# A change to a kernel

A Trainium2 kernel in raw Bass. Each change is traced through the code before it is run; then its result is given, and at the end why.

## The inputs

The reference program's inputs, by name, type and shape:

~~~text
x: float32 [4, 512, 512]
fside_BxS2xS2_0: float32 [4, 512, 512]
ctx_1024: float32 [4, 512, 256]
L0_attn_w_qa: float32 [512, 384]
L0_attn_q_norm_w: float32 [384]
L0_attn_w_qb: float32 [384, 3072]
L0_attn_w_kva: float32 [512, 192]
L0_attn_kv_norm_w: float32 [128]
L0_attn_w_kvb: float32 [128, 4096]
L0_attn_w_o: float32 [2048, 512]
L0_ffn_router_w: float32 [8, 512]
L0_ffn_w1: float32 [8, 512, 128]
L0_ffn_w2: float32 [8, 128, 512]
L0_ffn_w3: float32 [8, 512, 128]
~~~

## The kernel

This version passes the check below. Parts that the changes do not touch are left out, as marked.

~~~python
import concourse.bass as bass
from concourse import mybir
from contextlib import ExitStack
import math
B, L, D = 4, 512, 512
P = 128
TB = L // P
NT = B * TB
DC = D // P
H, DN, DR, DV = 16, 128, 64, 128
QL, KVL = 384, 128
QC = QL // P
AW = QL + KVL + DR
NPAIR = B * H // 2
GH = 8
# ... lines 16 to 20 left out
def decoder_layer(nc, x, fside, ctxw, w_qa, q_norm_w, w_qb, w_kva, kv_norm_w, w_kvb, w_o,
# ... lines 22 to 30 left out
    x1_dram = nc.dram_tensor("x_after_attention", (B, L, D), fp32, kind="Internal").ap()
    with es:
# ... lines 33 to 37 left out
        banks = [es.enter_context(nc.psum_tensor(f"bank{i}", [P, 512], fp32)) for i in range(8)]
# ... lines 39 to 65 left out
        CT = take(2 * 2 * (QC + 1) * L, fp16)
        CN = take(2 * 2 * TB * KVL, fp16)
        KR = take(2 * 3 * L, fp16)
        OT = take(2 * 2 * GH * L, fp16)
        XA = take(TB * D)
        XT = take(D)
        QN = take(2 * 2 * L, fp16)
        QR = take(2 * 3 * L, fp16)
        RT1, RT2 = take(TB * 2 * DR), take(TB * 2 * DR)
        RH = take(TB * 2 * 2 * DR, fp16)
        RL = take(TB * 2 * DR, fp16)
        PF = take(2 * L)
        PH = take(2 * 2 * L, fp16)
        PT = take(2 * 2 * TB * L, fp16)
# ... lines 80 to 85 left out
        KN = take(3 * P, fp16)
# ... lines 87 to 124 left out
        cf_made, ch_hi, ch_lo, kr_own, kr_made, cn_made, ct_t, kr_t, ct_te, kr_te = (
            sem(n) for n in ("cf_made", "ch_hi", "ch_lo", "kr_own", "kr_made", "cn_made", "ct_t", "kr_t", "ct_te", "kr_te"))
# ... lines 127 to 131 left out
        r_mm, r_rot, r_sum, r_hi, r_split, r_th, r_tl, r_teh, r_tel = (
            sem(n) for n in ("r_mm", "r_rot", "r_sum", "r_hi", "r_split", "r_th", "r_tl", "r_teh", "r_tel"))
        y_mm, y_added, xa_in, xa_out = sem("y_mm"), sem("y_added"), sem("xa_in"), sem("xa_out")
        TRI = ((0, 0), (0, 1), (1, 0))
        S_BANKS, T_BANK, O_BANK, Y_BANK, Q_BANK, R_BANK, P_BANK = (0, 1), 2, 3, 4, 5, 6, 7
        bank16 = [b_[:, :].bitcast(fp16) for b_ in banks]
        bankb = [b_[:, :].bitcast(bf16) for b_ in banks]
        def part(t, rows, par, tile):
            v = t.rearrange("p (g a q) -> p g a q", g=2, a=rows)
            if isinstance(par, int):
                return v[:, par, :, tile * P:(tile + 1) * P]
            return v[:, bass.ds(par, 1), :, bass.ds(tile * P, P)].rearrange("p g a q -> p (g a) q")
        def part_cn(par, tile):
            v = CN.rearrange("p (g l t c) -> p g l t c", g=2, l=2, t=TB)
            if isinstance(par, int):
                return v[:, par, :, tile, :]
            return v[:, bass.ds(par, 1), :, bass.ds(tile, 1), :].rearrange("p g l t c -> p (g l) (t c)")
        def ct(par, hl, chunk, tok, n):
            return at(CT, par * (2 * 4 * L) + (hl * 4 + chunk) * L + tok, n)
        def cn(par, hl, tile):
            return at(CN, par * (2 * TB * P) + (hl * TB + tile) * P, P)
        def kr(par, kind, tok, n):
            return at(KR, par * (3 * L) + kind * L + tok, n)
# ... lines 155 to 160 left out
        def ot(gpar, hl, head, tok, n):
            return at(OT, gpar * (2 * GH * L) + head * L + (hl * GH) * L + tok, n)
        def qn(h, hl, tok, n):
            return QN[:, (h * 2 + hl) * L + tok:(h * 2 + hl) * L + tok + n]
        def qr(par, kind, tok, n):
            return QR[:, (par * 3 + kind) * L + tok:(par * 3 + kind) * L + tok + n]
        def pt(hp, hl, kt, q, n):
            o = ((hp * 2 + hl) * TB + kt) * L + q
            return PT[:, o:o + n]
        def walk(eng, pair):
# ... lines 171 to 180 stand in the diff
            with eng.Fori(12, 15) as d:
                for j in range(2):
# ... lines 183 to 191 stand in the diff
        W1B, W3B, W2B = (take(E * D, bf16) for _ in range(3))
        RT = take(DC * E)
        moe = place[0]
        WF = take(TB * D)
        WC = take(TB * INNER)
        NX = take(TB * D)
        XS = take(TB * D)
        HF = take(TB * D)
# ... lines 200 to 202 left out
        QXT, QWT = take(DC * L, bf16), take(DC * L, bf16)
# ... lines 204 to 243 left out
        def later_sync(sp):
# ... lines 245 to 263 left out
            with sp.Fori(1, B) as b:
# ... lines 265 to 268 left out
            with sp.Fori(0, NT) as n:
# ... lines 270 to 272 left out
        def later_pool(pool):
# ... lines 274 to 278 left out
            with pool.Fori(0, B) as b:
# ... lines 280 to 297 left out
            with pool.Fori(0, NT) as n:
# ... lines 299 to 302 left out
        def later_act(act):
            act.preload_act_table_set("silu_and_others")
            with act.Fori(0, B) as b:
                for wid, l in LIN:
                    c, li = wid // P, b * 2 + l
                    for kind, made, rounded in ((0, x_q, qx_r), (1, w_q, qw_r)):
                        for t in range(TB):
                            act.wait_ge(made, li * TB + t + 1)
                            s = (XS if kind == 0 else HF)[:, t * D:t * D + wid]
                            act.activation(QX[:, t * D:t * D + wid], s, ACT.Copy, bias=-ROUND).then_inc(rounded, 1)
                        tr, te, dst = ((x_t, x_te, QXT), (w_t, w_te, QWT))[kind]
                        for t in range(TB):
                            act.wait_ge(tr, li * TB + t + 1)
                            act.activation(dst.rearrange("p (c q) -> p c q", c=DC)[:, 0:c, t * P:(t + 1) * P],
                                           bankb[4 + t % 2][:, 0:wid].rearrange("p (c q) -> p c q", c=c),
                                           ACT.Copy).then_inc(te, 1)
# ... lines 319 to 323 left out
            def front(n):
                act.wait_ge(m_t, n + 1)
                act.activation(XT32, banks[0][:, :], ACT.Copy).then_inc(m_t32, 1)
# ... lines 327 to 331 left out
            def evac(n):
                act.wait_ge(m_ht, n + 1)
                act.activation(MHT, bankb[6], ACT.Copy).then_inc(m_hte, 1)
# ... lines 335 to 337 left out
            with act.Fori(1, NT - 1) as n:
# ... lines 339 to 344 left out
        def later_dve(dve):
# ... lines 346 to 355 left out
            with dve.Fori(0, B) as b:
                for t in range(TB):
# ... lines 358 to 365 left out
                    dve.tensor_scalar(NX[:, t * D:(t + 1) * D], X, qmv[:, 0:1], qrs, ALU.subtract, ALU.mult)\
# ... lines 367 to 429 left out
            def norm(n):
# ... lines 431 to 439 left out
                dve.tensor_scalar(MXT, xall(n), mmv[:, 0:1], mrs, ALU.subtract, ALU.mult).then_inc(m_norm, 1)
# ... lines 441 to 445 left out
            def route(n):
# ... lines 447 to 451 left out
                dve.tensor_tensor(DZ, MX[:, 1:2], MX[:, 0:1], ALU.subtract).then_inc(m_dz, 1)
# ... lines 453 to 486 left out
            with dve.Fori(1, NT - 1) as n:
# ... lines 488 to 495 left out
        def later_pe(pe):
            pe.wait_ge(late_const, 1)
            with pe.Fori(0, B) as b:
                for wid, l in LIN:
# ... lines 500 to 533 left out
                    for t in range(TB):
                        if t >= 2:
                            pe.wait_ge(l_out, li * TB + t - 1)
                        for q in range(c):
                            last = pe.matmul(banks[6 + t % 2][:, :], QXT[:, q * L + t * P:q * L + (t + 1) * P],
                                             QWT[:, q * L:(q + 1) * L], start=(q == 0), stop=(q == c - 1))
# ... lines 540 to 589 left out
            with pe.Fori(1, NT - 1) as n:
# ... lines 591 to 602 left out
        def _(sp):
# ... lines 604 to 615 left out
            def load_xt(n):
                if isinstance(n, int) and n == 0:
                    sp.wait_ge(hw_lo, H)
                    sp.wait_ge(hw_hi, H)
                    sp.wait_ge(hw_ql, H)
                    sp.wait_ge(hw_ol, H)
                    sp.wait_ge(wa_lo, 1)
                    sp.wait_ge(hw_o, H)
                else:
                    sp.wait_ge(xn_made, n)
                xf = x.rearrange("b l n -> (b l) n")
                src = xf[n * P:(n + 1) * P, :] if isinstance(n, int) else xf[bass.ds(n * P, P), :]
                sp.dma_start(XT, src).then_inc(xt_in, 16)
# ... lines 629 to 632 left out
            def store_xa(b):
                sp.wait_ge(y_added, 8 * b + 8)
                dst = x1_dram[b] if isinstance(b, int) else x1_dram[bass.ds(b, 1)].rearrange("a l n -> (a l) n")
                sp.dma_start(dst.rearrange("(t p) n -> p t n", p=P),
                             XA.rearrange("p (t n) -> p t n", t=TB)).then_inc(xa_out, 16)
                sp.wait_ge(xa_out, 16 * b + 16)
            load_xt(0)
            load_xa(0)
            with sp.Fori(1, TB) as n:
                load_xt(n)
            for d in range(4):
                load_xt(TB + d)
# ... lines 645 to 653 stand in the diff
            store_xa(3)
            later_sync(sp)
        @block.gpsimd
        def _(pool):
            pool.memset(half, -0.5).then_inc(const_made, 1)
            pool.memset(phalf, 0.5).then_inc(const_made, 1)
            pool.memset(eone, math.e).then_inc(const_made, 1)
            for t, fill in ((ident16, 1.0), (identb, 1.0), (identf, 1.0)):
# ... lines 662 to 678 left out
                pool.wait_ge(s_max, G + 1)
                pool.tensor_tensor(NB[:, g % 2:g % 2 + 1], NEGM[:, g % 2:g % 2 + 1], sc_exp, ALU.mult)\
                    .then_inc(s_bias, 1)
            def rope_sum(i):
                pool.wait_ge(r_rot, i + 1)
                pool.tensor_tensor(RT1, RT1, RT2, ALU.add).then_inc(r_sum, 1)
            def rope_split(i):
# ... lines 686 to 706 stand in the diff
            pool.wait_ge(hw_ol, H)
            pool.memset(KN[:, P + DR:2 * P + DR], 0.0).then_inc(const_made, 1)
            for n in range(TB):
                prep_rstd(n)
                prep_norm(n)
            rope_sum(0)
            rope_split(0)
# ... lines 714 to 716 left out
        def _(act):
            act.preload_act_table_set("exp_and_others")
            act.wait_ge(units, 1)
            act.activation(WA[:, 0:DC * AW], SA, ACT.Copy, scale=ainv[:, 0:1]).then_inc(wa_hi, 1)
            def split_head(h, hp):
# ... lines 722 to 728 left out
                act.activation(HB[:, hp * 768:hp * 768 + 384].rearrange("p (c n) -> p c n", c=QC),
                               src[:, :, 0:DN], ACT.Copy, scale=ainv[:, 1:2])
                R3 = WR[:, 0:QC * H * DR].rearrange("p (c n) -> p c n", c=QC)
                dst = R3[:, :, h * DR:(h + 1) * DR] if isinstance(h, int) else R3[:, :, bass.ds(h * DR, DR)]
                act.activation(dst, src[:, :, DN:DN + DR], ACT.Copy, scale=ainv[:, 1:2])
                for kv in range(2):
                    act.activation(HK[:, hp * 512 + kv * 256:hp * 512 + kv * 256 + P],
                                   at(SK, h * 256 + kv * P, P), ACT.Copy, scale=ainv[:, 2 + kv:3 + kv])
                act.activation(HO[:, hp * 1024:hp * 1024 + D], at(SO, h * D, D), ACT.Copy,
                               scale=ainv[:, 4:5]).then_inc(hw_hi, 1)
            def head_products(h):
                act.wait_ge(hw_t, 2 * h + 2)
                act.activation(HKT, bank16[1][:, 0:512], ACT.Copy).then_inc(hw_tek, 1)
                act.wait_ge(hw_q, h + 1)
                q3 = WQ[:, 0:QC * H * DN].rearrange("p (c n) -> p c n", c=QC)
                act.activation(q3[:, :, bass.ds(h * DN, DN)], banks[2][:, 0:384].rearrange("p (c n) -> p c n", c=QC),
                               ACT.Copy).then_inc(hw_qh, 1)
                act.wait_ge(hw_o, h + 1)
                act.activation(at(WO, h * D, D), banks[3][:, :], ACT.Copy).then_inc(hw_oh, 1)
            split_head(0, 0)
            split_head(1, 1)
            with act.Fori(0, H // 2 - 1) as hh:
# ... lines 751 to 753 left out
            with act.Fori(H // 2 - 1, H // 2) as hh:
                for hp in range(2):
                    head_products(hh * 2 + hp)
            def prep_hi(n):
                act.wait_ge(xn_made, n + 1)
                if not (isinstance(n, int) and n == 0):
                    act.wait_ge(xn_t, n)
                act.activation(XH[:, 0:D], XN, ACT.Copy).then_inc(xn_hi, 1)
            def prep_te(n):
                act.wait_ge(xn_t, n + 1)
                act.activation(XNT, bank16[P_BANK][:, :], ACT.Copy).then_inc(xn_te, 1)
            def prep_squares(n):
                act.wait_ge(qa_mm, n + 1)
                act.activation(square_out[:, 0:QL], banks[P_BANK][:, 0:QL], ACT.Square, accum_out=ssq[:, 0:1])
                act.wait_ge(kv_mm, n + 1)
                act.activation(square_out[:, QL:QL + KVL], banks[Y_BANK][:, 0:KVL], ACT.Square,
                               accum_out=ssq[:, 1:2]).then_inc(sq_done, 1)
            def prep_scale(n):
                act.wait_ge(srq_made, n + 1)
                if not (isinstance(n, int) and n == 0):
                    act.wait_ge(ch_lo, n)
                act.activation(CF[:, 0:QL], banks[P_BANK][:, 0:QL], ACT.Copy, scale=srq[:, 0:1])
                act.activation(CF[:, QL:QL + KVL], banks[Y_BANK][:, 0:KVL], ACT.Copy,
                               scale=srq[:, 1:2]).then_inc(cf_made, 1)
            def prep_cn(n, par, tile):
                act.wait_ge(ch_lo, n + 1)
                act.activation(part_cn(par, tile), CH.rearrange("p (l c) -> p l c", l=2)[:, :, QL:QL + KVL],
                               ACT.Copy).then_inc(cn_made, 1)
            def exps(G, g):
# ... lines 783 to 787 left out
                act.activation(PF[:, (g % 2) * L:(g % 2) * L + n], banks[S_BANKS[g % 2]][:, 0:n], ACT.Exp,
                               bias=NB[:, g % 2:g % 2 + 1], scale=sc_exp,
                               accum_out=SUM[:, g % 2:g % 2 + 1]).then_inc(s_exp, 1)
            def pt_evac(i, g):
# ... lines 792 to 797 left out
                src = bank16[T_BANK].rearrange("p (l k q) -> p l k q", l=2, k=TB)
                act.activation(dst[:, :, 0:k + 1, k * P:(k + 1) * P], src[:, :, 0:k + 1, :],
                               ACT.Copy).then_inc(pt_te, 1)
            def out_hi(Hd, gpar, slot):
                act.wait_ge(pv_mm, Hd + 1)
                act.activation(ot(gpar, 0, slot, 0, L), banks[O_BANK][:, :], ACT.Copy).then_inc(o_hi, 1)
            def qn_hi_(Hd, h):
                act.wait_ge(qn_mm, Hd + 1)
                act.activation(qn(h, 0, 0, L), banks[Q_BANK][:, :], ACT.Copy).then_inc(qn_hi, 1)
            def rope_hi(i):
                act.wait_ge(r_sum, i + 1)
# ... lines 809 to 847 stand in the diff
                prep_squares(n)
                prep_scale(n)
# ... lines 850 to 856 stand in the diff
            out_hi(2 * NPAIR - 1, 1, GH - 1)
            later_act(act)
        @block.vector
        def _(dve):
            n_set = [0]
            def own(ins):
                n_set[0] += 1
# ... lines 864 to 894 left out
            dve.scalar_tensor_tensor(out=WA[:, DC * AW:2 * DC * AW], in0=SA, scalar=ainv[:, 0:1],
                                     in1=WA[:, 0:DC * AW], op0=ALU.mult, op1=ALU.subtract).then_inc(wa_lo, 1)
            def split_head(h, hp):
# ... lines 898 to 902 left out
                dve.scalar_tensor_tensor(out=b2[:, 1], in0=src[:, :, 0:DN], scalar=ainv[:, 1:2],
                                         in1=b2[:, 0], op0=ALU.mult, op1=ALU.subtract)
# ... lines 905 to 907 left out
                dve.scalar_tensor_tensor(out=r3(1), in0=src[:, :, DN:DN + DR], scalar=ainv[:, 1:2],
                                         in1=r3(0), op0=ALU.mult, op1=ALU.subtract)
                for kv in range(2):
                    o = hp * 512 + kv * 256
                    dve.scalar_tensor_tensor(out=HK[:, o + P:o + 2 * P], in0=at(SK, h * 256 + kv * P, P),
                                             scalar=ainv[:, 2 + kv:3 + kv], in1=HK[:, o:o + P],
                                             op0=ALU.mult, op1=ALU.subtract)
                o = hp * 1024
                dve.scalar_tensor_tensor(out=HO[:, o + D:o + 2 * D], in0=at(SO, h * D, D), scalar=ainv[:, 4:5],
                                         in1=HO[:, o:o + D], op0=ALU.mult, op1=ALU.subtract).then_inc(hw_lo, 1)
            def head_products(h):
                dve.wait_ge(hw_t, 2 * h + 1)
                dve.tensor_copy(HBT, bank16[0][:, 0:768]).then_inc(hw_teb, 1)
# ... lines 921 to 923 left out
                dve.tensor_tensor(q3l[:, :, bass.ds(h * DN, DN)], banks[2][:, 0:384].rearrange("p (c n) -> p c n", c=QC),
                                  q3[:, :, bass.ds(h * DN, DN)], ALU.subtract).then_inc(hw_ql, 1)
                dve.wait_ge(hw_oh, h + 1)
                dve.tensor_tensor(at(WO, (H + h) * D, D), banks[3][:, :], at(WO, h * D, D),
                                  ALU.subtract).then_inc(hw_ol, 1)
            split_head(0, 0)
            split_head(1, 1)
            with dve.Fori(0, H // 2 - 1) as hh:
# ... lines 932 to 934 left out
            with dve.Fori(H // 2 - 1, H // 2) as hh:
                for hp in range(2):
                    head_products(hh * 2 + hp)
            def prep_ln(n):
                dve.wait_ge(xt_in, 16 * n + 16)
                dve.bn_stats(st6, XT).then_inc(ln_stat, 1)
                dve.wait_ge(ln_stat, n + 1)
                dve.memset(carry, 0.0)
                dve.bn_aggr(mv, st6).then_inc(ln_agg, 1)
                dve.wait_ge(ln_agg, n + 1)
                dve.tensor_scalar(veps, mv[:, 1:2], 1e-5, None, ALU.add).then_inc(ln_var, 1)
            def prep_xn(n):
                dve.wait_ge(ln_rstd, n + 1)
                dve.tensor_scalar(XN, XT, mv[:, 0:1], rstd, ALU.subtract, ALU.mult).then_inc(xn_made, 1)
            def prep_lo(n):
                dve.wait_ge(xn_hi, n + 1)
                dve.tensor_tensor(XH[:, D:2 * D], XN, XH[:, 0:D], ALU.subtract).then_inc(xn_lo, 1)
            def prep_var(n):
# ... lines 953 to 958 stand in the diff
                ps = banks[Y_BANK]
                dve.wait_ge(cf_made, n + 1)
                cos = at(ROPE, tile * 2 * DR, DR)
                sin0 = at(ROPE, (TB + tile) * 2 * DR, DR // 2)
                sin1 = at(ROPE, (TB + tile) * 2 * DR + DR // 2, DR // 2)
                if not (isinstance(n, int) and n == 0):
                    dve.wait_ge(kr_t, n)
# ... lines 966 to 973 left out
                dve.tensor_copy(KN[:, 0:DR], KF[:, DR:2 * DR])
                dve.tensor_copy(KN[:, P:P + DR], KF[:, DR:2 * DR])
                dve.tensor_copy(KN[:, 2 * P + DR:3 * P], KF[:, DR:2 * DR]).then_inc(kr_own, 1)
                dve.wait_ge(kr_own, 4 * n + 4)
                dve.tensor_tensor(KN[:, DR:P], KF[:, DR:2 * DR], KN[:, 0:DR], ALU.subtract).then_inc(kr_made, 1)
            def prep_split(n):
                dve.wait_ge(cf_made, n + 1)
                if not (isinstance(n, int) and n == 0):
                    dve.wait_ge(ct_t, n)
                    dve.wait_ge(cn_made, n)
                dve.tensor_copy(CH[:, 0:512], CF).then_inc(ch_hi, 1)
                dve.wait_ge(ch_hi, n + 1)
                dve.tensor_tensor(CH[:, 512:1024], CF, CH[:, 0:512], ALU.subtract).then_inc(ch_lo, 1)
            def prep_out(n, par, tile):
                dve.wait_ge(ct_t, n + 1)
# ... lines 989 to 995 stand in the diff
                dve.wait_ge(s_mm, G + 1)
                dve.tensor_reduce(NEGM[:, g % 2:g % 2 + 1], banks[S_BANKS[g % 2]][:, 0:n], AX.X, ALU.max,
                                  negate=True).then_inc(s_max, 1)
            def normalise(G, g):
                n, k = ((g & 3) + 1) * P, g % 2
                dve.wait_ge(s_exp, G + 1)
                dve.reciprocal(RC[:, k:k + 1], SUM[:, k:k + 1]).then_inc(s_rc, 1)
# ... lines 1003 to 1007 left out
                p = PF[:, k * L:k * L + n]
                hi, lo = PH[:, k * 1024:k * 1024 + n], PH[:, k * 1024 + L:k * 1024 + L + n]
                dve.tensor_scalar(hi, p, R4[:, k:k + 1], None, ALU.mult).then_inc(s_hi, 1)
                dve.wait_ge(s_hi, G + 1)
                dve.scalar_tensor_tensor(out=lo, in0=p, scalar=R4[:, k:k + 1], in1=hi, op0=ALU.mult,
                                         op1=ALU.subtract).then_inc(s_lo, 1)
            def out_lo(Hd, gpar, slot):
                dve.wait_ge(o_hi, Hd + 1)
                dve.tensor_tensor(ot(gpar, 1, slot, 0, L), banks[O_BANK][:, :], ot(gpar, 0, slot, 0, L),
                                  ALU.subtract).then_inc(o_lo, 1)
            def qn_lo_(Hd, h):
                dve.wait_ge(qn_hi, Hd + 1)
                dve.tensor_tensor(qn(h, 1, 0, L), banks[Q_BANK][:, :], qn(h, 0, 0, L), ALU.subtract).then_inc(qn_lo, 1)
            def rotate(i):
                dve.wait_ge(r_mm, i + 1)
                if not (isinstance(i, int) and i == 0):
                    dve.wait_ge(r_split, i)
                q, (c, s) = banks[R_BANK][:, :], (ROPE[:, 0:512], ROPE[:, 512:1024])
                dve.tensor_tensor(RT1, q, c, ALU.mult)
                q4 = q.rearrange("p (a k d) -> p a k d", k=2, d=DR // 2)
                s4 = s.rearrange("p (a k d) -> p a k d", k=2, d=DR // 2)
                t4 = RT2.rearrange("p (a k d) -> p a k d", k=2, d=DR // 2)
                dve.tensor_tensor(t4[:, :, 0, :], q4[:, :, 1, :], s4[:, :, 0, :], ALU.mult)
                dve.tensor_tensor(t4[:, :, 1, :], q4[:, :, 0, :], s4[:, :, 1, :], ALU.mult).then_inc(r_rot, 1)
            def rope_out_hi(i, par):
                dve.wait_ge(r_th, i + 1)
                dve.tensor_copy(QR[:, par * 1536:par * 1536 + 1024], bank16[R_BANK]).then_inc(r_teh, 1)
            def rope_out_lo(i, par):
                dve.wait_ge(r_tl, i + 1)
                dve.tensor_copy(QR[:, par * 1536 + 1024:(par + 1) * 1536],
                                bank16[P_BANK if par == 0 else Y_BANK][:, 0:L]).then_inc(r_tel, 1)
            def add_y(q):
                dve.wait_ge(y_mm, q + 1)
                dve.wait_ge(xa_in, 16 * (q >> 3) + 16)
                xa = at(XA, (q & 3) * D, D)
                dve.scalar_tensor_tensor(out=xa, in0=banks[Y_BANK][:, :], scalar=sc_y, in1=xa, op0=ALU.mult,
                                         op1=ALU.add).then_inc(y_added, 1)
# ... lines 1045 to 1091 stand in the diff
            rotate(0)
# ... lines 1093 to 1103 stand in the diff
        def _(pe):
            pe.wait_ge(const_made, 11)
            def head_weights(h, hp):
                pe.wait_ge(hw_lo, h + 1)
                if not (isinstance(h, int) and h == 0):
                    pe.wait_ge(hw_teb, h)
                    pe.wait_ge(hw_tek, h)
                for a in range(6):
                    last = pe.transpose(bank16[0][:, a * P:(a + 1) * P],
                                        HB[:, hp * 768 + a * P:hp * 768 + (a + 1) * P], ident16[:, :])
                last.then_inc(hw_t, 1)
                for a in range(4):
                    last = pe.transpose(bank16[1][:, a * P:(a + 1) * P],
# ... lines 1117 to 1134 left out
            with pe.Fori(1, H // 2) as hh:
                for hp in range(2):
                    head_weights(hh * 2 + hp, hp)
            def prep_t(n):
                pe.wait_ge(xn_lo, n + 1)
                for a in range(8):
                    last = pe.transpose(bank16[P_BANK][:, a * P:(a + 1) * P], XH[:, a * P:(a + 1) * P], ident16[:, :])
                last.then_inc(xn_t, 1)
            def prep_mm(n):
                pe.wait_ge(xn_te, n + 1)
                for lo, wid, bank, done in ((0, QL, P_BANK, qa_mm), (QL, KVL + DR, Y_BANK, kv_mm)):
                    k = 0
                    for c in range(DC):
                        for a, b in TRI:
                            w = (b * DC + c) * AW + lo
                            last = pe.matmul(banks[bank][:, 0:wid], XNT[:, (a * DC + c) * P:(a * DC + c + 1) * P],
# ... lines 1151 to 1167 stand in the diff
                    pe.wait_ge(r_teh, i)
                for t in range(TB):
                    k = 0
                    for c in range(QC):
                        for a, b in TRI:
                            last = pe.matmul(banks[R_BANK][:, t * P:(t + 1) * P], ct(bp, a, c, t * P, P),
                                             wr(b, c, i & 7), start=(k == 0), stop=(k == 3 * QC - 1))
# ... lines 1175 to 1187 stand in the diff
                for t in range(TB):
                    last = pe.transpose(bank[:, t * P:(t + 1) * P], RL[:, t * P:(t + 1) * P], ident16[:, :])
                last.then_inc(r_tl, 1)
            def nope_mm(i, h):
                bp, Hd = (i >> 3) & 1, 2 * i + h
                if not (isinstance(i, int) and i == 0 and h == 0):
                    pe.wait_ge(qn_lo, Hd)
                k = 0
                for c in range(QC):
                    for a, b in TRI:
                        last = pe.matmul(banks[Q_BANK][:, :], wq(a, c, (i & 7) * 2 + h), ct(bp, b, c, 0, L),
                                         start=(k == 0), stop=(k == 3 * QC - 1))
                        k += 1
                last.then_inc(qn_mm, 1)
            def scores(i, j, g):
# ... lines 1203 to 1206 left out
                if g == 0:
                    pe.wait_ge(r_teh, i + 1)
                    pe.wait_ge(r_tel, i + 1)
                    pe.wait_ge(kr_te, 4 * (i >> 3) + 4)
# ... lines 1211 to 1219 left out
            def probs_t(i, g):
# ... lines 1221 to 1224 left out
                for hl in range(2):
                    for kt in range(k + 1):
                        o = (g % 2) * 1024 + hl * L + kt * P
                        last = pe.transpose(bank16[T_BANK][:, (hl * 4 + kt) * P:(hl * 4 + kt + 1) * P], PH[:, o:o + P],
                                            ident16[:, :])
                last.then_inc(pt_t, 1)
            def values(i, h):
                Hd, bp = 2 * i + h, (i >> 3) & 1
                pe.wait_ge(pt_te, 4 * Hd + 4)
                pe.wait_ge(cn_made, 4 * (i >> 3) + 4)
                if not (isinstance(i, int) and i == 0 and h == 0):
                    pe.wait_ge(o_lo, Hd)
                for kt in range(TB):
                    for n, (a, b) in enumerate(TRI):
                        last = pe.matmul(banks[O_BANK][:, kt * P:L], cn(bp, a, kt), pt(h, b, kt, kt * P, L - kt * P),
                                         start=(kt == 0 and n == 0), stop=(kt == TB - 1 and n == 2))
                last.then_inc(pv_mm, 1)
            def project(q, heads, prep=None):
                gp = (q >> 2) & 1
                if heads[0] == 0:
                    pe.wait_ge(o_lo, 8 * (q >> 2) + 8)
# ... lines 1246 to 1252 stand in the diff
                                         start=(k == 0 and n == 0), stop=(k == GH - 1 and n == 2))
# ... lines 1254 to 1305 stand in the diff
                prep_t(n)
                if n:
                    pe.wait_ge(kr_te, n)
                prep_mm(n)
                prep_t2(n)
            rope_mm(0)
            pe.wait_ge(ct_te, TB)
# ... lines 1313 to 1323 stand in the diff
def rope_table():
    import numpy as np
    base, factor, orig = 10000.0, 16.0, 2048
    inv = (1.0 / base ** (np.arange(0, DR, 2, dtype=np.float32) / DR)).astype(np.float32)
    wavelen = 2.0 * np.pi / inv
    ramp = np.clip((orig / wavelen - 1.0) / 3.0, 0.0, 1.0).astype(np.float32)
    inv = (inv * (1.0 - ramp) + inv / factor * ramp).astype(np.float32)
    ang = np.outer(np.arange(L, dtype=np.float32), inv).astype(np.float32)
# ... lines 1332 to 1339 left out
def kernel(**inputs):
# ... lines 1341 to 1350 left out
    args.append(nc.dram_tensor("out_0", (B, L, D), _mybir.dt.float32, kind="ExternalOutput").ap())
# ... lines 1352 to 1354 left out
~~~

## The check

Each version is built for the chip and then run in the instruction-level simulator with its race detector on. The run must end, and the outputs must be finite and agree with the reference within bounds. A version can fail by a data race, a semaphore race, a deadlock, NaN or inf, wrong values, a read of memory that it has not written, or a refusal by the build. The simulator fills memory that was never written with NaN and refuses most reads of bytes that still belong to an earlier tile. The race detector takes semaphore waits and drains, with what follows from them, as order. Queue order serves between TensorE's matmuls and transposes, except in the row-tile case below; on another engine it does not order a compute instruction's write after an earlier compute instruction's read, whatever the distance. It also counts as data races, when nothing orders them, two engines on one PSUM bank and 32-partition quadrant, reads included; two matmuls from different row tiles of one tiling mode into one bank and quadrant; and two Pool instructions in which different Q7 cores both read or both write the same 16 partitions, the cores being counted from each operand's start partition. A wait on an engine's compute instruction covers its earlier compute instructions. Most reads of SBUF or PSUM bytes last written under another tensor's name are refused, padding included.

## Change 1, to the kernel above

~~~diff
--- before.py
+++ after.py
@@ -171,10 +171,10 @@
             def prep_of(d):
                 n = d + TB
                 return n, (n >> 2) & 1, n & 3
-            for d in range(2):
+            for d in range(3):
                 for j in range(2):
                     pair(2 * d + j, j, first=(d + j == 0), prep=prep_of(d))
-            with eng.Fori(2, 12) as d:
+            with eng.Fori(3, 12) as d:
                 prep = prep_of(d)
                 for j in range(2):
                     pair(d * 2 + j, j, prep=prep)
@@ -183,9 +183,11 @@
                     pair(d * 2 + j, j)
             for j in range(2):
                 pair(30 + j, j, last=(j == 1))
-        def projection_of(i, j, g):
-            q = {2: i - 5, 6: i - 4}.get(g) if j == 1 else None
-            return None if q is None or (isinstance(q, int) and q < 0) else q
+        PROJECT = {(0, 7): (4, range(0, 4)), (1, 0): (5, range(4, 6)), (1, 3): (5, range(6, 8)),
+                   (1, 5): (4, range(0, 1)), (1, 7): (4, range(1, 5)), (0, 0): (5, range(5, 8))}
+        ADD = {(1, 4): 5, (0, 1): 5}
+        def started(q):
+            return not (isinstance(q, int) and q < 0)
         place[0] = 0
         XALL = take(NT * D)
         W1S, W3S = take(E * D), take(E * D)
@@ -645,9 +647,9 @@
             with sp.Fori(1, 3) as b:
                 load_xt(4 * b + 4)
                 load_xt(4 * b + 5)
+                load_xt(4 * b + 6)
                 store_xa(b - 1)
                 load_xa(b)
-                load_xt(4 * b + 6)
                 load_xt(4 * b + 7)
             store_xa(2)
             load_xa(3)
@@ -686,21 +688,21 @@
                 pool.wait_ge(r_hi, i + 1)
                 v = RH.rearrange("p (a k d) -> p a k d", k=2, d=DR)
                 pool.tensor_tensor(RL.rearrange("p (a d) -> p a d", d=DR),
-                                   RT1.rearrange("p (a d) -> p a d", d=DR), v[:, :, 0, :], ALU.subtract)
-                pool.tensor_copy(v[:, :, 1, :], v[:, :, 0, :]).then_inc(r_split, 1)
+                                   RT1.rearrange("p (a d) -> p a d", d=DR), v[:, :, 0, :], ALU.subtract)\
+                    .then_inc(r_split, 1)
             def pair(i, j, first=False, last=False, prep=None):
                 for g in range(8):
                     bias(8 * i + g, g)
+                    if not last:
+                        if g == 3:
+                            rope_sum(i + 1)
+                        if g == 4:
+                            rope_split(i + 1)
                     if prep is not None and j == 0:
                         if g == 0:
                             prep_rstd(prep[0])
                         if g == 4:
                             prep_norm(prep[0])
-                    if not last:
-                        if g == 1:
-                            rope_sum(i + 1)
-                        if g == 2:
-                            rope_split(i + 1)
             pool.wait_ge(hw_lo, H)
             pool.wait_ge(hw_o, H)
             pool.wait_ge(hw_ql, H)
@@ -809,39 +811,40 @@
                 if not (isinstance(i, int) and i == 0):
                     act.wait_ge(r_tl, i)
                 v = RH.rearrange("p (a k d) -> p a k d", k=2, d=DR)
+                act.activation(v[:, :, 1, :], RT1.rearrange("p (a d) -> p a d", d=DR), ACT.Copy)
                 act.activation(v[:, :, 0, :], RT1.rearrange("p (a d) -> p a d", d=DR), ACT.Copy).then_inc(r_hi, 1)
             def pair(i, j, first=False, last=False, prep=None):
                 G = 8 * i
                 for g in range(8):
                     exps(G + g, g)
+                    if g == 2:
+                        qn_hi_(2 * i + 1, 1)
+                    if g == 5 and not first:
+                        Hd = 2 * i - 1
+                        out_hi(Hd, (Hd >> 3) & 1, Hd & 7)
+                    if g == 7:
+                        Hd = 2 * i
+                        out_hi(Hd, (Hd >> 3) & 1, Hd & 7)
+                    if not last:
+                        if g == 3:
+                            rope_hi(i + 1)
+                        if g == 6:
+                            qn_hi_(2 * i + 2, 0)
+                    if prep is not None and j == 0:
+                        if g == 0:
+                            prep_hi(prep[0])
+                        if g == 2:
+                            prep_te(prep[0])
+                        if g == 4:
+                            prep_squares(prep[0])
+                        if g == 5:
+                            prep_scale(prep[0])
+                        if g == 7:
+                            prep_cn(*prep)
                     if g >= 2:
                         pt_evac(i, g - 2)
                     elif not first:
                         pt_evac(i - 1, g + 6)
-                    if g == 2 and not first:
-                        Hd = 2 * i - 1
-                        out_hi(Hd, (Hd >> 3) & 1, Hd & 7)
-                    if g == 6:
-                        Hd = 2 * i
-                        out_hi(Hd, (Hd >> 3) & 1, Hd & 7)
-                    if not last:
-                        if g == 1:
-                            rope_hi(i + 1)
-                        if g == 5:
-                            qn_hi_(2 * i + 2, 0)
-                        if g == 7:
-                            qn_hi_(2 * i + 3, 1)
-                    if prep is not None and j == 0:
-                        if g == 0:
-                            prep_hi(prep[0])
-                        if g == 1:
-                            prep_te(prep[0])
-                        if g == 3:
-                            prep_squares(prep[0])
-                        if g == 4:
-                            prep_scale(prep[0])
-                        if g == 5:
-                            prep_cn(*prep)
             for n in range(TB):
                 prep_hi(n)
                 prep_te(n)
@@ -850,7 +853,6 @@
                 prep_cn(n, 0, n)
             rope_hi(0)
             qn_hi_(0, 0)
-            qn_hi_(1, 1)
             walk(act, pair)
             pt_evac(NPAIR - 1, 6)
             pt_evac(NPAIR - 1, 7)
@@ -953,6 +955,7 @@
                 dve.wait_ge(sq_done, n + 1)
                 dve.tensor_scalar(sv[:, 0:1], ssq[:, 0:1], ua2[:, 0:1], 1e-6, ALU.mult, ALU.add)
                 dve.tensor_scalar(sv[:, 1:2], ssq[:, 1:2], ua2[:, 1:2], 1e-6, ALU.mult, ALU.add).then_inc(sv_made, 1)
+            def prep_srq(n):
                 dve.wait_ge(srq_pow, n + 1)
                 dve.tensor_scalar(srq, srq, amx[:, 0:1], None, ALU.mult).then_inc(srq_made, 1)
             def prep_rope(n, tile):
@@ -989,7 +992,7 @@
                 dve.tensor_copy(part(CT, 8, par, tile), bank16[P_BANK].rearrange("p (a q) -> p a q", a=8))\
                     .then_inc(ct_te, 1)
                 dve.wait_ge(kr_t, n + 1)
-                dve.tensor_copy(part(KR, 3, par, tile), bank16[Y_BANK][:, L:L + 3 * P].rearrange("p (a q) -> p a q", a=3))\
+                dve.tensor_copy(part(KR, 3, par, tile), bank16[R_BANK][:, 0:3 * P].rearrange("p (a q) -> p a q", a=3))\
                     .then_inc(kr_te, 1)
             def row_max(G, g):
                 n = ((g & 3) + 1) * P
@@ -1045,47 +1048,51 @@
             def pair(i, j, first=False, last=False, prep=None):
                 G = 8 * i
                 for g in range(8):
+                    if prep is not None and j == 0 and g == 5:
+                        prep_srq(prep[0])
                     row_max(G + g, g)
+                    if prep is not None and j == 0 and g == 0:
+                        prep_ln(prep[0])
                     if g > 0:
                         normalise(G + g - 1, g - 1)
                     elif not first:
                         normalise(G - 1, 7)
+                    if g == 2:
+                        qn_lo_(2 * i + 1, 1)
+                    if g == 5 and not first:
+                        Hd = 2 * i - 1
+                        out_lo(Hd, (Hd >> 3) & 1, Hd & 7)
+                    if not last:
+                        if g == 3:
+                            rotate(i + 1)
+                        if g == 6:
+                            qn_lo_(2 * i + 2, 0)
+                        if g == 7:
+                            rope_out_hi(i + 1, 1 - j)
+                            rope_out_lo(i + 1, 1 - j)
+                    if g == 7:
+                        Hd = 2 * i
+                        out_lo(Hd, (Hd >> 3) & 1, Hd & 7)
                     if prep is not None and j == 0:
                         if g == 0:
-                            prep_ln(prep[0])
                             prep_xn(prep[0])
                         if g == 1:
                             prep_lo(prep[0])
                         if g == 4:
                             prep_var(prep[0])
+                        if g == 6:
                             prep_rope(prep[0], prep[2])
                             prep_split(prep[0])
-                        if g == 6:
-                            prep_out(*prep)
-                    if g == 3 and not first:
-                        Hd = 2 * i - 1
-                        out_lo(Hd, (Hd >> 3) & 1, Hd & 7)
-                    if g == 7:
-                        Hd = 2 * i
-                        out_lo(Hd, (Hd >> 3) & 1, Hd & 7)
-                    if not last:
-                        if g == 1:
-                            rotate(i + 1)
-                        if g == 5:
-                            rope_out_hi(i + 1, 1 - j)
-                        if g == 6:
-                            rope_out_lo(i + 1, 1 - j)
-                            qn_lo_(2 * i + 2, 0)
-                        if g == 7:
-                            qn_lo_(2 * i + 3, 1)
-                    q = projection_of(i, j, g)
-                    if q is not None:
-                        add_y(q)
+                    if prep is not None and j == 1 and g == 1:
+                        prep_out(*prep)
+                    if (j, g) in ADD and started(i - ADD[j, g]):
+                        add_y(i - ADD[j, g])
             for n in range(TB):
                 prep_ln(n)
                 prep_xn(n)
                 prep_lo(n)
                 prep_var(n)
+                prep_srq(n)
                 prep_rope(n, n)
                 prep_split(n)
                 prep_out(n, 0, n)
@@ -1093,11 +1100,10 @@
             rope_out_hi(0, 0)
             rope_out_lo(0, 0)
             qn_lo_(0, 0)
-            qn_lo_(1, 1)
             walk(dve, pair)
             normalise(8 * NPAIR - 1, 7)
             out_lo(2 * NPAIR - 1, 1, GH - 1)
-            for q in range(NPAIR - 4, NPAIR):
+            for q in range(NPAIR - 5, NPAIR):
                 add_y(q)
             later_dve(dve)
         @block.tensor
@@ -1151,17 +1157,21 @@
                                              WA[:, w:w + wid], start=(k == 0), stop=(k == 3 * DC - 1))
                             k += 1
                     last.then_inc(done, 1)
-            def prep_t2(n):
+            def prep_t2(n, i=None):
                 pe.wait_ge(ch_lo, n + 1)
                 for a in range(8):
                     last = pe.transpose(bank16[P_BANK][:, a * P:(a + 1) * P], CH[:, a * P:(a + 1) * P], ident16[:, :])
                 last.then_inc(ct_t, 1)
                 pe.wait_ge(kr_made, n + 1)
+                if i is not None:
+                    pe.wait_ge(r_teh, i + 1)
                 for a in range(3):
-                    last = pe.transpose(bank16[Y_BANK][:, L + a * P:L + (a + 1) * P], KN[:, a * P:(a + 1) * P],
+                    last = pe.transpose(bank16[R_BANK][:, a * P:(a + 1) * P], KN[:, a * P:(a + 1) * P],
                                         ident16[:, :])
                 last.then_inc(kr_t, 1)
-            def rope_mm(i):
+            def rope_mm(i, prep=None):
+                if prep is not None:
+                    pe.wait_ge(kr_te, prep[0] + 1)
                 bp = (i >> 3) & 1
                 pe.wait_ge(ct_te, 4 * (i >> 3) + 4)
                 if not (isinstance(i, int) and i == 0):
@@ -1175,13 +1185,14 @@
                             k += 1
                 last.then_inc(r_mm, 1)
             def rope_t_hi(i):
-                pe.wait_ge(r_split, i + 1)
+                pe.wait_ge(r_hi, i + 1)
                 for t in range(TB):
                     for h in range(2):
                         last = pe.transpose(bank16[R_BANK][:, h * L + t * P:h * L + (t + 1) * P],
                                             RH[:, (t * 2 + h) * P:(t * 2 + h + 1) * P], ident16[:, :])
                 last.then_inc(r_th, 1)
             def rope_t_lo(i, par):
+                pe.wait_ge(r_split, i + 1)
                 if not (isinstance(i, int) and i == 0):
                     pe.wait_ge(r_tel, i)
                 bank = bank16[P_BANK if par == 0 else Y_BANK]
@@ -1246,7 +1257,7 @@
                     if not (isinstance(q, int) and q == 0):
                         pe.wait_ge(y_added, q)
                     if prep is not None:
-                        pe.wait_ge(kr_te, prep[0] + 1)
+                        pe.wait_ge(kr_made, prep[0] + 1)
                 for k in heads:
                     for n, (a, b) in enumerate(TRI):
                         last = pe.matmul(banks[Y_BANK][:, :], ot(gp, a, k, (q & 3) * P, P), wo(b, gp * GH + k),
@@ -1254,52 +1265,47 @@
                 if heads[-1] == GH - 1:
                     last.then_inc(y_mm, 1)
             def pair(i, j, first=False, last=False, prep=None):
-                has_y = not (isinstance(i, int) and i < 4)
                 for g in range(8):
                     scores(i, j, g)
+                    if prep is not None and j == 1 and g == 0:
+                        prep_t2(prep[0], i)
+                    if prep is not None and j == 0:
+                        if g == 2:
+                            pe.wait_ge(r_tel, i + 1)
+                            prep_t(prep[0])
+                        if g == 3:
+                            if started(i - 5):
+                                pe.wait_ge(y_added, i - 4)
+                            prep_mm(prep[0])
+                    if g == 1:
+                        nope_mm(i, 1)
+                    if g == 4 and not first:
+                        values(i - 1, 1)
+                    if not last:
+                        if g == 2:
+                            rope_mm(i + 1, prep if j == 1 else None)
+                        if g == 5:
+                            nope_mm(i + 1, 0)
+                        if g == 6:
+                            rope_t_hi(i + 1)
+                            if prep is not None:
+                                if j == 1:
+                                    pe.wait_ge(ct_te, prep[0] + 1)
+                                else:
+                                    pe.wait_ge(kr_made, prep[0] + 1)
+                            rope_t_lo(i + 1, 1 - j)
+                    if g == 6:
+                        values(i, 0)
+                    if (j, g) in PROJECT:
+                        back, heads = PROJECT[j, g]
+                        if started(i - back):
+                            if j == 0 and g == 7:
+                                pe.wait_ge(r_tel, i + 2)
+                            project(i - back, heads, prep if j == 0 else None)
                     if g >= 2:
                         probs_t(i, g - 2)
                     elif not first:
                         probs_t(i - 1, g + 6)
-                    if g == 2 and not first:
-                        values(i - 1, 1)
-                    if g == 6:
-                        values(i, 0)
-                    if not last:
-                        if g == 0:
-                            rope_mm(i + 1)
-                        if g == 5:
-                            rope_t_hi(i + 1)
-                            nope_mm(i + 1, 0)
-                        if g == 6:
-                            rope_t_lo(i + 1, 1 - j)
-                        if g == 7:
-                            nope_mm(i + 1, 1)
-                    if prep is not None and j == 0:
-                        if g == 1:
-                            prep_t(prep[0])
-                        if g == 3:
-                            if has_y:
-                                if not (isinstance(i, int) and i == 4):
-                                    pe.wait_ge(y_added, i - 4)
-                            prep_mm(prep[0])
-                        if g == 6:
-                            prep_t2(prep[0])
-                    if has_y:
-                        if j == 0 and g == 7:
-                            pe.wait_ge(r_tel, i + 2)
-                            project(i - 4, range(0, 3), prep)
-                    if j == 1 and not (isinstance(i, int) and i < 5):
-                        if g == 0:
-                            project(i - 5, range(3, 6))
-                        if g == 1:
-                            project(i - 5, range(6, 8))
-                        if g == 3:
-                            project(i - 4, range(0, 3))
-                        if g == 4:
-                            project(i - 4, range(3, 6))
-                        if g == 5:
-                            project(i - 4, range(6, 8))
             for n in range(TB):
                 if n:
                     pe.wait_ge(ct_te, n)
@@ -1313,11 +1319,11 @@
             rope_t_hi(0)
             rope_t_lo(0, 0)
             nope_mm(0, 0)
-            nope_mm(0, 1)
             walk(pe, pair)
             for g in (6, 7):
                 probs_t(NPAIR - 1, g)
             values(NPAIR - 1, 1)
+            project(NPAIR - 5, range(5, GH))
             for q in range(NPAIR - 4, NPAIR):
                 project(q, range(GH))
             later_pe(pe)
~~~

### Trace

1. The diff, hunk by hunk.
 - `walk`: 3 unrolled trips instead of 2, then `Fori(3, 12)`.
 - `projection_of` is replaced by the tables `PROJECT` and `ADD` and by `started` (Y_BANK = 4, OT, XA, `y_mm`, `y_added`).
 - sp: `load_xt(4 * b + 6)` moves before `store_xa(b - 1)`.
 - pool: the second half of RH is no longer copied here. `r_split` now sits on the RL subtract, and `rope_sum`/`rope_split` move to g=3/4.
 - act: `rope_hi` writes both halves of RH; other calls are re-slotted; `qn_hi_(1, 1)` leaves the prologue.
 - dve: `prep_srq` is split off; `prep_out` reads KR's transposes from R_BANK (6), columns 0:384, instead of Y_BANK; calls are re-slotted; the tail adds NPAIR-5.
 - pe: `prep_t2` writes KN's transposes into R_BANK, with an optional `r_teh` wait; `rope_mm` gains an optional `kr_te` wait; `rope_t_hi` waits `r_hi` and `rope_t_lo` waits `r_split`; `project` waits `kr_made`; the schedule and tail change.

2. RH, RL, RT1. Is the second half of RH ready for `rope_t_hi`? ACT issues `act.activation(v[:, :, 1, :], ...)` and then the `v[:, :, 0, :]` copy with `.then_inc(r_hi, 1)`. A wait on the later covers the earlier, and PE does `pe.wait_ge(r_hi, i + 1)`. Overwrite side: ACT does `act.wait_ge(r_tl, i)`, and PE's `rope_t_lo(i-1)` follows `rope_t_hi(i-1)` on the queue. Pool's read of RH precedes `r_split`, which `rope_t_lo` waits for. RL: `rope_split(i)` waits `r_hi` i+1, which lies behind `r_tl` i, so PE has read the old RL. RT1: `rotate(i)` waits `r_split` i, behind Pool's read and, through `r_hi`, behind both ACT reads. Closed. ACT writing fp16 to SBUF from an SBUF input is legal.

3. KR's move into R_BANK, steady state. For i = 1 (j=1, d=0, n=4), `prep_t2(prep[0], i)` at g=0 waits `r_teh` 2, so DVE has copied rope 1's transposes out of bank 6 before the KN transposes land there. DVE's `prep_out` at j=1, g=1 reads bank 6 and increments `kr_te`. At g=2 PE calls `rope_mm(i + 1, prep if j == 1 else None)`, whose first line is `pe.wait_ge(kr_te, prep[0] + 1)`, here 5. The bank is handed over in order. Closed for trips with a prep. From d=12 on there is no prep and no KN transpose, so no such wait is needed.

4. KR's move into R_BANK, prologue. The PE loop over n in 0..3 runs `prep_t(n)`, then `if n: pe.wait_ge(kr_te, n)`, `prep_mm(n)`, `prep_t2(n)`. For n = 1, 2, 3 the wait `kr_te` n lies before the next KN transposes, so bank 6 is free for those. After n = 3 comes `rope_mm(0)`. Does it wait for DVE's last read of bank 6?
 - It is called with `prep=None`, so the new `kr_te` wait is skipped.
 - It runs `pe.wait_ge(ct_te, 4 * (i >> 3) + 4)`, that is `ct_te` ≥ 4.
 - For i = 0 the guard skips `pe.wait_ge(r_teh, i)`.
 - It then issues `pe.matmul(banks[R_BANK][:, t * P:(t + 1) * P], ...)`, t = 0..3, over all 512 fp32 columns and 128 partitions of bank 6.

5. The other side is DVE in `prep_out(3, 0, 3)`: `dve.wait_ge(ct_t, n + 1)`; the CT copy out of P_BANK with `.then_inc(ct_te, 1)`, bringing `ct_te` to 4; then `dve.wait_ge(kr_t, n + 1)`; then `dve.tensor_copy(part(KR, 3, par, tile), bank16[R_BANK][:, 0:3 * P]...)` with `.then_inc(kr_te, 1)`, bringing `kr_te` to 4. The increment that PE waits for belongs to the copy before the bank 6 read. So `ct_te` = 4 says nothing about the second copy, which is issued after it.

6. Could something else order the two? `kr_t` runs from PE to DVE and only puts the transposes before the read. The last `kr_te` wait in PE's prologue is for value 3, at n = 3, before `prep_mm(3)`. `pe.wait_ge(ct_te, TB)` stands after `rope_mm(0)` and names `ct_te` again. The `kr_te` ≥ 4 wait is in `scores` at g == 0, after `rope_mm(0)`. `rope_mm(0)`'s body between the waits and the matmuls is fully printed. Nothing orders the matmuls after the DVE copy. Under the earlier layout KR was read from Y_BANK, which `rope_mm(0)` does not write, so the missing wait was harmless there.

7. Consequence: the TensorE write and the VectorE read meet in bank 6, in all four 32-partition quadrants, and also in the same bytes (the fp16 columns 0:384 are the first 768 bytes). The Trainium skill's PSUM page names exactly this pairing, a TensorE write against a VectorE read on one bank and quadrant, as `PSUM_COLLISION`, with no arbitration by the hardware. The detector goes by semaphore order, so the absence of a wait is enough whatever the timing.

8. Remaining places: Y_BANK projection order. Project q=0 starts at i=4, j=0, g=7 with heads 0..3, then i=5 at g=0 heads 4..5, at g=3 heads 6..7; `add_y(0)` is at i=5, g=4. For odd q, q=1: heads 0 at i=5 g=5, 1..4 at g=7, 5..7 at i=6 g=0; `add_y(1)` at i=6, g=1. `prep_mm` at i=6, g=3 waits `y_added` 2, which is 1+1. Each start and stop falls once per q. Closed.

9. Without prep, `rope_t_lo` into Y_BANK at j=0, g=6 needs `add_y(i-5)` done. DVE issues it at g=1, ahead of `rotate(i + 1)` at g=3; `r_rot`, `r_sum`, `r_hi` and `r_split` carry that to PE, and a wait on an engine's compute instruction covers its earlier compute instructions. Closed.

10. XT order: token tile 10 is normalised at i=12, g=0, and `add_y(7)`, which brings `y_added` to 8 for `store_xa(0)`, comes at i=12, g=1. With `load_xt(10)` now before `store_xa(0)` in the b=1 trip, no cycle arises. Tile 11 is wanted at i=14, while `add_y(8)` at i=13 follows `load_xa(1)`. The tail projects heads 5..7 of q = 27 and adds 27..31; i=31, j=1, g=7 supplied heads 1..4 of 27. Closed.

11. OT reuse: q=3 ends at i=8, g=0, while heads of the third group first overwrite group parity 0 in `out_hi` at i=8, g=7, behind `pv_mm` from a later PE instruction. Closed.

12. Weighing. The single fault is the unordered pair of step 5, bank 6 written by `rope_mm(0)` against the last KR read in `prep_out(3)`. It lies in the prologue, before the re-slotted pairs begin, and holds on every schedule as far as semaphore order goes. Wrong KR values could follow, but the race is met first. The forecast is a data race on PSUM bank 6.

Verdict before the run: it fails with a data race (chance of passing: 4 in 100).

### Result

The version failed with a data race.

~~~text
PsumBankConflict: PSUM bank conflict (core 0): PE WRITE(bank6) and the earlier DVE READ(bank6) both use PSUM bank 6, partitions 0-31, and nothing orders them: the earlier instruction is DVE instruction #235 and engine PE is only synchronized with DVE instructions through #234.
Prior Instruction I-2605 : DVE TensorCopy wait:S[kr_t]>=4 out=[dt.float16@arena_set+52096:[[104400, 128], [512, 3], [1, 128]]] in=[dt.float16@bank6_set:[[1024, 128], [1, 384]]]  update:S[kr_te]++1
Current Instruction I-5492 :  PE Matmult wait:S[ct_te]>=4 out=[dt.float32@bank6_set:[[512, 128], [1, 128]]] in=[dt.float16@arena_set+16896:[[104400, 128], [1, 128]], dt.float16@arena_set+41472:[[104400, 128], [1, 128]]] start_tensor_calc=True stop_tensor_calc=False tile_size=(128, 128) tile_position=(0, 0) 
~~~

## Trying a fix

Steps 4 to 6 found this fault. The message's DVE TensorCopy #235, waiting `kr_t` >= 4, is the KR copy in `prep_out(3)`; the PE Matmult waiting `ct_te` >= 4 is `rope_mm(0)`. The repair must order it after `kr_te` reaches `TB`; before the call is the only unguarded handover printed.

~~~diff
--- before.py
+++ after.py
@@ -1315,4 +1315,5 @@
                 prep_mm(n)
                 prep_t2(n)
+            pe.wait_ge(kr_te, TB)
             rope_mm(0)
             pe.wait_ge(ct_te, TB)
~~~

The fourth `kr_te` increment sits on the copy that reads bank 6, so the wait orders that read before the matmuls. No cycle arises: `prep_out(3)` needs only `ct_t` and `kr_t` at 4, both raised by `prep_t2(3)` earlier on PE, and DVE reaches `rotate(0)` only afterwards. The remaining risk is a second fault in the re-slotted pairs, where left-out waits of `scores` and `pt_evac` matter; the printed handovers there appear ordered. Chance of passing: 84 in 100.

The patched version passed the check.

The pass confirms the cause: the wait orders the KR copy out of bank 6 before `rope_mm(0)` writes there. The patch cures the fault and leaves the rest of the change as it is. The waits of `scores` and `pt_evac` that the forecast names were left out of the print, but the patch rests on none of them. The patched version was not run on a chip.

## Why change 1 failed

The rule is the checker's bank and quadrant rule: two engines on one PSUM bank and quadrant need an order, and a wait on an engine's compute instruction covers its earlier compute instructions, never the next one. In the passing kernel the KR read was of `Y_BANK`, which `rope_mm(0)` does not write.

A chip is exposed too (not run): the collision that step 7 names mostly corrupts the read, and the matmul could overwrite KR's transposes before they are copied.

The trace in hindsight. The forecast was right, and steps 4 to 6 decided it. Recounted: the 384 fp16 columns are 768 bytes; the in-loop wait at n = 4 is `kr_te` 5; `y_added` 2 is reached by `add_y(1)` at i = 6, g = 1. Step 10 leans on `load_xa`, whose body is left out. The trace named no second fault, and the run of the patched version showed none.

To carry over. When a PSUM read is moved to another bank, list the next accesses by other engines to that bank and quadrant, reads included, the prologue call with its skipped guards among them. Check that their waits, directly or through other engines, cover that very read or a later compute instruction of the reading engine, and not only the copy issued just before it.
